# A change to a kernel

A Trainium2 kernel in raw Bass. Each change is traced through the code before it is run; then its result is given, and at the end why.

## The inputs

From the reference program:

~~~python
kernel_name = 'mk_early_fusion_d1_tok_img1024_r4_64d3b9'
~~~

The reference program's inputs, by name, type and shape:

~~~text
x: float32 [8, 512, 256, 4]
txt: float32 [8, 77, 256]
L0_tok_weight: float32 [256, 4]
L0_tok_weighted_sum: float32 [256, 256]
L0_attn_in_proj_weight: float32 [768, 256]
L0_attn_in_proj_bias: float32 [768]
L0_attn_logit_scale: float32 [16, 1, 1]
L0_attn_head_scale: float32 [16, 1, 1]
L0_attn_out_w: float32 [256, 256]
L0_attn_out_b: float32 [256]
L0_ffn_gamma1: float32 [256]
L0_ffn_Wq: float32 [256, 256]
L0_ffn_bq: float32 [256]
L0_ffn_Wdown: float32 [256, 64]
L0_ffn_bdown: float32 [64]
L0_ffn_Wup: float32 [64, 512]
L0_ffn_bup: float32 [512]
L0_ffn_Wo: float32 [256, 256]
L0_ffn_bo: float32 [256]
L0_ffn_gamma2: float32 [256]
L0_ffn_Wg: float32 [256, 8]
L0_ffn_bg: float32 [8]
L0_ffn_We: float32 [8, 256, 256]
~~~

## The kernel

This version passes the check below. Parts that the changes do not touch are left out, as marked.

~~~python
import concourse.bass as bass
from concourse import mybir
from contextlib import ExitStack
F32 = mybir.dt.float32
BF16 = mybir.dt.bfloat16
F16 = mybir.dt.float16
U32 = mybir.dt.uint32
I32 = mybir.dt.int32
ALU = mybir.AluOpType
ACT = mybir.ActivationFunctionType
AX = mybir.AxisListType
P = 128
B = 8
# ... lines 14 to 16 left out
H, HD = 16, 16
FX = D * 4
XC = FX // P
IMG_TILES = N_IMG * B // P
TOKENS = (N_IMG + N_TXT) * B
TILES = -(-TOKENS // P)
TAIL = TOKENS - (TILES - 1) * P
LAT = 64
E = 8
BIG = float(2 ** 120)
RSQRT_MAGIC = 0x5F3759DF
LN_EPS, RMS_EPS = 1e-5, 1e-6
MEAN, RS, NM, RR = range(4)
NR = MEAN
SH = 16.0
ROOT = 27.0 / 8
XB = 6
# ... lines 34 to 40 stand in the diff
NBIAS = 3 * D + D + D + D + E
BC = -(-NBIAS // P)
def wait(eng, sem, value):
    if not isinstance(value, int) or value > 0:
# ... lines 45 to 51 stand in the diff
        body(i, i % unroll)
# ... lines 53 to 59 stand in the diff
            body(i, i % unroll)
def real(i, k):
    return not isinstance(i, int) or 0 <= i + k < TILES
def build(nc, x, txt, wst_in, w_rep, in_w, logit, head, out_w, g1, wq, wd, bd, wu, bu, bv, bo, bq, bg,
          wo, g2, wg, we, biases, bscale_c, ident_c, amask_c, fmask_c, out):
    with ExitStack() as ctx, ExitStack() as phase1:
        def sb(name, shape, dt=F32, stack=ctx):
            return stack.enter_context(nc.sbuf_tensor(name, shape, dt))
        def halves(name, shape):
            return sb(name + "_h", shape, F16), sb(name + "_l", shape, F16)
        def sem(name):
            return ctx.enter_context(nc.semaphore(name))
        h_all = sb("h_all", [P, TILES, D])
        cf_all = sb("cf_all", [P, TILES, 4])
# ... lines 74 to 83 left out
        ls = sb("ls", [P, H])
        inv_ls = sb("inv_ls", [P, H])
        half_ls = sb("half_ls", [P, 2 * H])
# ... lines 87 to 96 left out
        neghalf = sb("neghalf", [P, TILES])
        root_c = [sb(f"root_c{k}", [P, 2 * H]) for k in range(3)]
# ... lines 99 to 101 left out
        kpad = sb("kpad", [P, H // 2, 4, HD])
        vaug = [sb(f"vaug{p}", [P, H, HD + 1]) for p in range(2)]
# ... lines 104 to 107 left out
        qpad = sb("qpad", [P, H, 32])
# ... lines 109 to 111 left out
        sq = sb("sq", [P, 2 * H, HD])
        ss = sb("ss", [P, 2 * H])
        half_ss = sb("half_ss", [P, 2 * H])
        shifted = sb("shifted", [P, 2 * H])
        rn = sb("rn", [P, 2 * H])
        rt = sb("rt", [P, 2 * H])
# ... lines 118 to 140 left out
        gain = {n: sb1(f"gain_{n}", [P, KC]) for n in ("head", "one", "g1", "g2")}
# ... lines 142 to 149 left out
        st1 = sb1("st1", [P, TILES, 6])
        warm = sb1("warm", [P, 1])
        bv_s = sb1("bv_s", [P, KC])
        bank = [ctx.enter_context(nc.psum_tensor(f"bank{n}", [P, 512], F32)) for n in range(8)]
        def product(dst, a_h, a_l, b_h, b_l, chunks, start=True, stop=True):
            for c in range(chunks):
                nc.tensor.matmul(dst, a_h(c), b_h(c), start=start and c == 0, stop=False)
                nc.tensor.matmul(dst, a_h(c), b_l(c), start=False, stop=False)
                last = nc.tensor.matmul(dst, a_l(c), b_h(c), start=False, stop=stop and c == chunks - 1)
            return last
        def rows_times(dst, t_h, t_l, w_h, w_l, bias=None):
            last = product(dst, lambda c: t_h[:, c, :], lambda c: t_l[:, c, :], w_h, w_l, KC, stop=bias is None)
            if bias is not None:
# ... lines 163 to 174 left out
        txt_tiles = TILES - IMG_TILES
        early = IMG_TILES - 8
# ... lines 177 to 193 left out
        pieces += [(outw, outw_h, outw_l, "head", c, slice(0, D)) for c in range(KC)]
# ... lines 195 to 205 left out
        names = ("ls_ready", "a_xn", "a_xnps", "a_xth", "a_xtl", "a_qkm", "a_vm", "a_sq", "a_qkr", "a_v", "a_ss", "a_half",
                 "a_shift", "a_guess", "a_qk", "a_qkt", "a_s", "a_max", "a_sub", "a_exp", "a_prt", "a_av", "a_rsum",
                 "a_on", "a_onps", "a_onh", "a_onl", "a_out", "a_h", "half_ready", "a_mean", "a_keep", "p_newton", "p_rn", "p_kpad", "p_bias",
                 "bvec_ps", "bvec_ready")
        (ls_ready, a_xn, a_xnps, a_xth, a_xtl, a_qkm, a_vm, a_sq, a_qkr, a_v, a_ss, a_half,
         a_shift, a_guess, a_qk, a_qkt, a_s, a_max, a_sub, a_exp, a_prt, a_av, a_rsum,
         a_on, a_onps, a_onh, a_onl, a_out, a_h, half_ready, a_mean, a_keep, p_newton, p_rn, p_kpad, p_bias,
         bvec_ps, bvec_ready) = map(sem, names)
        b_xt, b_qk, b_v, b_s, b_o, b_ot = bank[0], (bank[1], bank[7]), *bank[2:6]
        b_out = b_ot[:, D:2 * D]
        def attn_pe(pe):
# ... lines 217 to 230 left out
            def scores(pairs):
                for pair in pairs:
                    for j in range(4):
                        q = slice(32 * j, 32 * j + 32)
                        last = nc.tensor.matmul(b_s[q, pair * 64:pair * 64 + 64], q_t[q, pair, :], k_t[q, pair, :],
# ... lines 236 to 246 left out
            def scored(i):
                if real(i, 0):
                    first = isinstance(i, int) and i == 0
                    if first:
                        pe.wait_ge(a_qkt, i + 1)
                    wait(pe, a_sub, i)
                    pe.wait_ge(a_qkm, i + 1)
                    nc.tensor.matmul(b_s[:, :], am[:, 0:P], am[:, P:], start=True, stop=True,
                                     skip_group_check=True)
                    if not first:
                        settle(pe, c_in)
                        pe.wait_ge(a_qkt, i + 1)
                    scores(range(0, 4))
                    scores(range(4, 8)).then_inc(a_s, 1)
            def summed(i, p):
# ... lines 262 to 267 stand in the diff
                    rows_times(b_qk[p][:, :], *xt[p], lambda c: inw_h[:, c, 0:2 * D],
                               lambda c: inw_l[:, c, 0:2 * D], slice(0, 2 * D)).then_inc(a_qkm, 1)
                if real(i, 1):
                    pe.wait_ge(a_xtl, i + 2)
                    wait(pe, a_v, i + 1)
                    rows_times(b_v[:, 0:D], *xt[1 - p], lambda c: inw_h[:, c, 2 * D:3 * D],
                               lambda c: inw_l[:, c, 2 * D:3 * D]).then_inc(a_vm, 1)
                if real(i, 3):
                    pe.wait_ge(a_xn, i + 4)
                    wait(pe, a_xtl, i + 3)
                    for c in range(KC):
                        last = nc.tensor.transpose(b_xt[:, c * P:(c + 1) * P], xn[:, c * P:(c + 1) * P], ident[:, :])
# ... lines 280 to 288 stand in the diff
                summed(i, p)
                rows(i, p)
                turned(i)
            return body, scored, summed, rows, turned
        def attn_act(act):
            def turned(i):
                if real(i, -1):
                    act.wait_ge(a_onps, i)
                    wait(act, a_out, i - 1)
                    nc.scalar.activation(on_h[:, :, :], b_ot[:, 0:D], ACT.Copy).then_inc(a_onh, 1)
            def body(i, p, part=None):
                if real(i, 3) and part != 1:
                    settle(act, tokw_ready)
                    wait(act, a_xnps, i + 3)
                    at = bass.ds(i + 3, 1)
                    nc.scalar.activation(xn[:, :], h_all[:, at, :].squeeze(1), ACT.Identity,
                                         bias=cf_all[:, at, NM:NM + 1].squeeze(1),
                                         scale=cf_all[:, at, RS:RS + 1].squeeze(1)).then_inc(a_xn, 1)
                if part == 0:
                    return
                if real(i, 0):
                    act.wait_ge(a_sub, i + 1)
                    wait(act, a_prt, i)
                    nc.scalar.activation(pr[:, :, :], sc[:, :, :], ACT.Exp).then_inc(a_exp, 1)
                if real(i, -3):
                    settle(act, tokw_ready)
                    act.wait_ge(a_h, i - 2)
                    wait(act, a_keep, i - 3)
                    at = bass.ds(i - 3, 1)
                    hi = h_all[:, at, :].squeeze(1)
                    nc.scalar.activation(moment[:, :], hi, ACT.Copy, scale=-1.0 / (SH * D),
                                         accum_out=cf_all[:, at, MEAN:MEAN + 1].squeeze(1)).then_inc(a_mean, 1)
                    settle(act, tokw_ready)
                    act.wait_ge(a_mean, i - 2)
                    nc.scalar.activation(moment[:, :], hi, ACT.Square, bias=cf_all[:, at, MEAN:MEAN + 1].squeeze(1), scale=1.0 / SH,
                                         accum_out=cf_all[:, at, RS:RS + 1].squeeze(1)).then_inc(a_keep, 1)
                if real(i, 2):
                    act.wait_ge(a_qkm, i + 3)
                    wait(act, a_ss, i + 2)
                    nc.scalar.activation(sq[:, :, :], b_qk[p][:, :], ACT.Square, scale=1.0 / WS).then_inc(a_sq, 1)
                    wait(act, p_kpad, i + 1)
                    nc.scalar.activation(kr[p][:, :], b_qk[p][:, D:2 * D], ACT.Copy, scale=ROOT * ROOT / WS).then_inc(a_qkr, 1)
                if real(i, 1):
                    act.wait_ge(a_vm, i + 2)
                    wait(act, a_av, i)
                    nc.scalar.activation(vaug[1 - p][:, :, 0:HD], b_v[:, 0:D], ACT.Copy, scale=1.0 / WS).then_inc(a_v, 1)
                if real(i, 3):
                    act.wait_ge(a_xnps, i + 4)
                    wait(act, a_vm, i + 2)
                    nc.scalar.activation(xt[1 - p][0][:, :, :], b_xt[:, 0:D], ACT.Copy).then_inc(a_xth, 1)
                if part != 2:
                    turned(i)
            return body, turned
        def attn_dve(dve):
            s3 = b_s[:, :].rearrange("p (h m) -> p h m", h=H)
            o3 = b_o[:, 0:H * 17].rearrange("p (h d) -> p h d", d=17)
            def added(j):
                settle(dve, tokw_ready)
                dve.wait_ge(a_out, j + 1)
                dve.wait_ge(p_bias, j + 1)
                hj = h_all[:, bass.ds(j, 1), :].squeeze(1)
                nc.vector.scalar_tensor_tensor(out=hj, in0=b_out, scalar=1.0 / WS, in1=hj,
                                               op0=ALU.mult, op1=ALU.add).then_inc(a_h, 1)
# ... lines 352 to 355 left out
            def divided(i):
                if real(i, -1):
                    dve.wait_ge(a_rsum, i)
                    wait(dve, a_onps, i - 1)
                    nc.vector.tensor_tensor(on[:, :, :], o3[:, :, 0:HD], rsum[:, :].unsqueeze(2).to_broadcast([P, H, HD]),
                                            ALU.mult).then_inc(a_on, 1)
            def body(i, p, part=None):
                early = part is None
                if real(i, 0):
                    dve.wait_ge(a_s, i + 1)
                    nc.vector.tensor_reduce(smax[:, :], s3, AX.X, ALU.max).then_inc(a_max, 1)
                if real(i, 0):
                    dve.wait_ge(a_max, i + 1)
# ... lines 369 to 382 stand in the diff
                if not early and part != 2:
                    divisor(i)
                if part != 2:
                    divided(i)
                if real(i, 1):
                    dve.wait_ge(a_qkr, i + 2)
                    dve.wait_ge(p_rn, i + 2)
                    nc.vector.tensor_tensor(qn[:, :, :], b_qk[1 - p][:, 0:D].rearrange("p (h d) -> p h d", d=HD),
                                            rn[:, 0:H].unsqueeze(2).to_broadcast([P, H, HD]),
                                            ALU.mult).then_inc(a_qk, 1)
# ... lines 393 to 408 left out
                if real(i, 3):
                    dve.wait_ge(a_xth, i + 4)
                    nc.vector.tensor_tensor(xt[1 - p][1][:, :, :], b_xt[:, 0:D], xt[1 - p][0][:, :, :],
                                            ALU.subtract).then_inc(a_xtl, 1)
            return body, divisor, divided, added
        def attn_pool(pool):
            def body(i, p):
                if real(i, 2):
                    n = 9 * (i + 2)
                    k = 0
                    def step(op, last=False):
                        nonlocal k
                        k += 1
                        op.then_inc(p_rn if last else p_newton, 1)
                        if not last:
                            pool.wait_ge(p_newton, n + k)
                    pool.wait_ge(a_guess, i + 3)
                    step(nc.gpsimd.tensor_tensor(rt[:, :], rn[:, :], rn[:, :], ALU.mult))
                    step(nc.gpsimd.tensor_tensor(rt[:, :], rt[:, :], half_ss[:, :], ALU.mult))
                    step(nc.gpsimd.tensor_tensor(rt[:, :], rt[:, :], root_c[0][:, :], ALU.subtract))
                    step(nc.gpsimd.tensor_tensor(rt[:, :], rt[:, :], rt[:, :], ALU.mult))
                    step(nc.gpsimd.tensor_tensor(rt[:, :], rt[:, :], root_c[1][:, :], ALU.add))
                    step(nc.gpsimd.tensor_tensor(rn[:, :], rn[:, :], rt[:, :], ALU.mult))
                    step(nc.gpsimd.tensor_tensor(rt[:, :], rn[:, :], rn[:, :], ALU.mult))
                    step(nc.gpsimd.tensor_tensor(rt[:, :], rt[:, :], half_ss[:, :], ALU.mult))
                    step(nc.gpsimd.tensor_tensor(rt[:, :], root_c[2][:, :], rt[:, :], ALU.subtract))
                    step(nc.gpsimd.tensor_tensor(rn[:, :], rn[:, :], rt[:, :], ALU.mult), last=True)
                    raw = kr[p]
                    settle(pool, consts_ready)
                    pool.wait_ge(a_qkr, i + 3)
                    pool.wait_ge(p_rn, i + 3)
                    wait(pool, a_qkt, i + 2)
                    nc.gpsimd.tensor_tensor(kpad[:, :, 0:4:3, :], raw[:, :].rearrange("p (a s d) -> p a s d", s=2, d=HD),
                                            rn[:, H:].rearrange("p (a s) -> p a s", s=2).unsqueeze(3).to_broadcast([P, 8, 2, HD]),
                                            ALU.mult).then_inc(p_kpad, 1)
                if real(i, 1):
                    if isinstance(i, int) and i == -1:
                        pool.wait_ge(bvec_ready, 1)
                    settle(pool, consts_ready)
                    pool.wait_ge(a_xn, i + 2)
                    hi = h_all[:, bass.ds(i + 1, 1), :].squeeze(1)
                    nc.gpsimd.tensor_tensor(hi, hi, bvec[:, :], ALU.add).then_inc(p_bias, 1)
            return body
        with nc.Block() as block:
            @block.sync
            def _(sp):
# ... lines 455 to 465 left out
                full = TILES - 1 - IMG_TILES
                sp.wait_ge(txt_zero, 1)
                load(txt_in, (h_all[:, IMG_TILES:TILES - 1, :], txt[0:full * P, :].rearrange("(n p) f -> p n f", p=P)),
                     (h_all[0:TAIL, TILES - 1, :], txt[full * P:full * P + TAIL, :]))
                for i in range(4, IMG_TILES):
# ... lines 471 to 475 left out
                    if i == 5:
                        load(wa_in, (inw[:, :, :], in_w.rearrange("(c p) n -> p c n", p=P)),
                             (outw[:, :, :], out_w.rearrange("(c p) n -> p c n", p=P)), (headw[:, :], head))
                    if i == 7:
                        load(b_in, (bv_s[:, :], bv), (bo_s[:, :], bo.unsqueeze(0).to_broadcast([P, D])),
                             (bq_s[:, :], bq.unsqueeze(0).to_broadcast([P, D])),
                             (bg_s[:, :], bg.unsqueeze(0).to_broadcast([P, E])), (bias_f[:, :], biases),
                             (bias_s[:, :], bscale_c), (ls[:, :], logit.unsqueeze(0).to_broadcast([P, H])))
# ... lines 484 to 490 left out
                    if i == 11:
                        load(c_in, (ident[:, :], ident_c), (am_f[:, :], amask_c), (fm_f[:, :], fmask_c))
# ... lines 493 to 501 left out
            def _(act):
# ... lines 503 to 512 left out
                def piece(n):
                    w, w_h, _, of, c, part = pieces[n]
# ... lines 515 to 522 left out
                    nc.scalar.activation(w_h[:, c, part], w[:, c, part], ACT.Identity,
                                         scale=gain[of][:, c:c + 1]).then_inc(w_hi, 1)
# ... lines 525 to 554 left out
            def _(pool):
                nc.gpsimd.memset(h_all[96:128, TILES - 1, :], 0.0).then_inc(txt_zero, 1)
# ... lines 557 to 566 left out
                nc.gpsimd.memset(qpad[:, :, :], 0.0)
# ... lines 568 to 576 left out
                coefficients(pool, IMG_TILES, TILES)
                pool.wait_ge(wa_in, 16 * 3)
                nc.gpsimd.tensor_scalar(gain["head"][:, :], headw[:, :], WS, None, ALU.mult).then_inc(gains_ready, 1)
# ... lines 580 to 583 left out
                nc.gpsimd.tensor_tensor(bv_l[:, :, :], wide, bv_h[:, :, :], ALU.subtract).then_inc(bv_ready, 1)
# ... lines 585 to 590 left out
                for lo in range(0, early, 8):
                    coefficients(pool, lo, lo + 8)
                attn_pool(pool)(-2, 0)
            @block.vector
            def _(dve):
                def low(i):
                    dve.wait_ge(hi_ready, i + 1)
                    nc.vector.tensor_tensor(x_t[i % XT][1][:, :, :], xbuf[i % XB][:, :, :], x_t[i % XT][0][:, :, :],
                                            ALU.subtract).then_inc(lo_ready, 1)
# ... lines 600 to 605 left out
                def weight_low(d):
                    dve.wait_ge(tokw_hi, d + 1)
                    nc.vector.tensor_tensor(tokw_l[:, 2 * d:2 * d + 2, :], tokw[:, 2 * d:2 * d + 2, :],
                                            tokw_h[:, 2 * d:2 * d + 2, :], ALU.subtract).then_inc(tokw_ready, 1)
# ... lines 610 to 621 left out
                def piece(n):
                    w, w_h, w_l, of, c, part = pieces[n]
                    dve.wait_ge(w_hi, n + 1 if n < 14 else n + 2)
                    nc.vector.scalar_tensor_tensor(out=w_l[:, c, part], in0=w[:, c, part], scalar=gain[of][:, c:c + 1],
                                                   in1=w_h[:, c, part], op0=ALU.mult, op1=ALU.subtract).then_inc(w_lo, 1)
                def biases_split():
# ... lines 628 to 635 left out
                    for k in range(3):
                        nc.vector.tensor_copy(bias_p[k][:, :], bias_l[k][:, :]).then_inc(parts_ready, 1)
                        dve.wait_ge(parts_ready, k + 1)
                        if k < 2:
                            linked(nc.vector.tensor_tensor(bias_l[k + 1][:, :], bias_l[k][:, :], bias_p[k][:, :], ALU.subtract))
# ... lines 641 to 645 left out
                low(0)
# ... lines 647 to 651 left out
                for i in range(1, IMG_TILES):
                    low(i)
# ... lines 654 to 659 left out
                    if i == LS_AT + 1:
                        nc.vector.memset(half_ls[:, H:2 * H], 0.5)
                        dve.wait_ge(ls_ready, 1)
                        nc.vector.tensor_scalar(half_ls[:, 0:H], inv_ls[:, :], 0.5 * WS * WS, None, ALU.mult).then_inc(half_ready, 1)
                    if i == BVEC_AT + 4:
                        dve.wait_ge(half_ready, 1)
                        dve.wait_ge(bvec_ps, 1)
                        nc.vector.tensor_scalar(bvec[:, :], bank[7][:, 0:D], 1.0 / WS, None, ALU.mult).then_inc(bvec_ready, 1)
# ... lines 668 to 673 left out
                    if i == WU_AT:
                        dve.wait_ge(w_hi, 15)
                        nc.vector.tensor_tensor(wu_c[LAT:P, :], wu_s[LAT:P, :], wu_t[LAT:P, :], ALU.subtract)
                        nc.vector.tensor_tensor(bu_l[LAT:LAT + 2, :], bu_s[LAT:LAT + 2, :], bu_h[LAT:LAT + 2, :],
                                                ALU.subtract).then_inc(bu_ready, 1)
# ... lines 679 to 709 left out
        qn = sb("qn", [P, H, HD])
# ... lines 711 to 716 left out
        rsum = sb("rsum", [P, H])
        on = sb("on", [P, H, HD])
        on_h, on_l = halves("on_t", [P, KC, P])
        frsum = sb("frsum", [P, H])
        fon = sb("fon", [P, H, HD])
# ... lines 722 to 724 left out
        cf = sb("cf", [P, 4])
        vtmp = sb("vtmp", [P, 1])
        var4 = sb("var4", [P, AHEAD])
        ms = sb("ms", [P, 1])
        mse = sb("mse", [P, 1])
        ms2 = sb("ms2", [P, 1])
        x1 = sb("x1", [P, D])
        x1b = sb("x1b", [P, D])
        hn = [sb(f"hn{p}", [P, D]) for p in range(2)]
        hn_h, hn_l = halves("hn_t", [P, KC, P])
# ... lines 735 to 741 stand in the diff
        junk = sb("junk", [P, D])
        ss2 = sb("ss2", [P, 1])
        t2 = sb("t2", [P, 1])
        r2 = [sb(f"r2_{p}", [P, 1]) for p in range(2)]
        logits = sb("logits", [P, E])
        h2_t = [halves(f"h2_t{p}", [P, KC, P]) for p in range(2)]
        gmax = sb("gmax", [P, 1])
        gexp = sb("gexp", [P, E])
        gsum = sb("gsum", [P, 1])
        grec = sb("grec", [P, 1])
# ... lines 752 to 756 left out
        def first_coefficients(pool, part):
            wide = [P, AHEAD]
            mean, rs, nm, rr = (cf_all[:, 0:AHEAD, k:k + 1].squeeze(2) for k in (MEAN, RS, NM, RR))
            if part == 0:
                pool.wait_ge(a_keep, AHEAD)
                nc.gpsimd.tensor_copy(var4[:, :], rs).then_inc(p_mv, AHEAD)
                pool.wait_ge(p_mv, AHEAD)
                nc.gpsimd.tensor_tensor(rr, var4[:, :], ln_eps[:, :].to_broadcast(wide), ALU.add).then_inc(p_var, AHEAD)
                pool.wait_ge(p_var, AHEAD)
                nc.gpsimd.tensor_tensor(rs, rr, neghalf[:, 0:AHEAD], ALU.pow).then_inc(p_rs, AHEAD)
            if part == 1:
                pool.wait_ge(p_rs, AHEAD)
                nc.gpsimd.tensor_tensor(rr, var4[:, :], rs, ALU.mult)
                nc.gpsimd.tensor_scalar(nm, mean, SH, None, ALU.mult).then_inc(p_ms, AHEAD)
                pool.wait_ge(p_ms, AHEAD)
                nc.gpsimd.tensor_tensor(nm, nm, rs, ALU.mult)
                nc.gpsimd.tensor_tensor(rr, rr, rs, ALU.mult).then_inc(p_mse, AHEAD)
            if part == 2:
                pool.wait_ge(p_mse, AHEAD)
                nc.gpsimd.tensor_tensor(var4[:, :], rr, rms_eps[:, :].to_broadcast(wide), ALU.add).then_inc(p_rms, AHEAD)
                pool.wait_ge(p_rms, AHEAD)
                nc.gpsimd.tensor_tensor(rr, var4[:, :], neghalf[:, 0:AHEAD], ALU.pow).then_inc(p_rr, AHEAD)
            if part == 3:
                pool.wait_ge(p_rr, AHEAD)
                nc.gpsimd.tensor_tensor(cf_all[:, 0:AHEAD, NR:NR + 1].squeeze(2), rr, nm, ALU.mult)
                nc.gpsimd.tensor_tensor(rr, rr, rs, ALU.mult).then_inc(p_all, AHEAD)
        def ffn_coefficients(pool, j):
            at = bass.ds(j, 1)
            if isinstance(j, int) and j == AHEAD:
# ... lines 786 to 807 left out
        names = ("f_hn", "p_hnl", "hn_in", "f_q", "f_down", "f_lat", "f_qraw", "f_qpad", "f_kv", "f_kvt", "f_qt",
                 "f_s", "f_max", "f_sub", "f_exp", "f_prt", "f_av", "f_of", "f_rsum", "f_on", "f_onps", "f_onh", "f_onl",
                 "f_wo", "f_x2", "f_ss2", "f_logit", "f_h2ps", "f_h2h", "f_h2l", "f_gate", "f_gmax", "f_gexp", "f_grec",
                 "f_gmul", "f_we", "f_comb", "f_acc", "f_x1", "p_x1", "p_hx2", "p_t2", "p_r2", "p_latl", "out_done")
        (f_hn, p_hnl, hn_in, f_q, f_down, f_lat, f_qraw, f_qpad, f_kv, f_kvt, f_qt,
         f_s, f_max, f_sub, f_exp, f_prt, f_av, f_of, f_rsum, f_on, f_onps, f_onh, f_onl,
         f_wo, f_x2, f_ss2, f_logit, f_h2ps, f_h2h, f_h2l, f_gate, f_gmax, f_gexp, f_grec,
         f_gmul, f_we, f_comb, f_acc, f_x1, p_x1, p_hx2, p_t2, p_r2, p_latl, out_done) = map(sem, names)
        b_q, b_s3, b_o3, b_turn, b_we, b_hn, b_kv = bank[0], bank[1], bank[2], bank[3], bank[4:6], bank[6], bank[7]
        b_down, b_gate, b_wo = b_kv[:, 0:P], b_hn[:, D:D + E], b_hn[:, 0:D]
        EP = 2
        STEPS = E // EP
        def ffn_pe(pe):
            a_body, a_scored, a_summed, a_rows, a_turned = attn_pe(pe)
            def experts(i, p, s):
                if real(i, -2):
                    wait(pe, f_comb, (i - 2) * STEPS + s - 1)
                    if isinstance(i, int) and i == 2 and s == 1:
                        pe.wait_ge(a_h, TILES)
                    rows_times(b_we[s % 2][:, :], *h2_t[p], lambda c: we_h[:, c, s * EP:(s + 1) * EP, :],
                               lambda c: we_l[:, c, s * EP:(s + 1) * EP, :]).then_inc(f_we, 1)
            def scores(pairs):
                for pair in pairs:
# ... lines 831 to 838 stand in the diff
                for pair in pairs:
                    for j in range(4):
                        q = slice(32 * j, 32 * j + 32)
                        last = nc.tensor.matmul(b_o3[q, pair * 32:pair * 32 + 32], v48[p][q, pair, 16:48],
                                                fpr_t[q, pair, :], start=True, stop=True)
                return last
            def scored(i):
                if real(i, 0):
                    pe.wait_ge(f_qt, i + 1)
                    nc.tensor.matmul(b_s3[:, :], fm[:, 0:P], fm[:, P:], start=True, stop=True,
# ... lines 849 to 855 left out
            def turned(i):
                if real(i, -1):
                    pe.wait_ge(f_on, i)
                    wait(pe, f_h2l, i - 1)
                    if isinstance(i, int) and i == 1:
                        pe.wait_ge(a_sub, TILES)
# ... lines 862 to 866 left out
            def asked(i):
                if real(i, 1):
                    pe.wait_ge(hn_in, 32 * (i + 2))
                    wait(pe, f_qraw, i + 1)
                    if isinstance(i, int) and i == -1:
                        pe.wait_ge(a_xtl, TILES)
                    rows_times(b_q[:, 0:D], hn_h, hn_l, lambda c: wq_h[:, c, :],
                               lambda c: wq_l[:, c, :]).then_inc(f_q, 1)
            def down(i):
                if real(i, 1):
                    wait(pe, f_kvt, i + 1)
# ... lines 878 to 884 left out
            def up(i):
                if real(i, 1):
                    pe.wait_ge(p_latl, i + 2)
                    wait(pe, f_kvt, i + 1)
                    nc.tensor.matmul(b_kv[:, :], lat_h[:, :], wu_c[:, :], start=True, stop=False)
                    nc.tensor.matmul(b_kv[:, :], lat_l[:, :], wu_b[:, :], start=False, stop=True).then_inc(f_kv, 1)
            def summed(i, p):
                if real(i, 0):
                    settle(pe, c_in)
                    pe.wait_ge(f_prt, i + 1)
                    wait(pe, f_of, i)
                    if isinstance(i, int) and i == 0:
                        pe.wait_ge(a_v, TILES)
# ... lines 898 to 904 left out
            def body(i, p):
                scored(i)
                gated(i, p)
                turned(i)
                asked(i)
                experts(i, p, 0)
                down(i)
                experts(i, p, 1)
                projected(i)
                up(i)
                summed(i, p)
                experts(i, p, 2)
                turned_x2(i)
                experts(i, p, 3)
            def join(i):
                p, t = i % 2, i - JOIN
# ... lines 921 to 967 left out
            return body, join
        def ffn_act(act):
# ... lines 970 to 1005 left out
            def first(i):
# ... lines 1007 to 1020 left out
            def rows(i, p):
                if real(i, 3):
                    settle(act, ls_ready)
                    wait(act, p_hnl, i + 2)
                    wait(act, hn_in, 32 * (i + 2))
                    act.wait_ge(p_all, i + 4)
                    at = bass.ds(i + 3, 1)
                    for rows in (hn[1 - p], hn_r[1 - p][0]):
                        last = nc.scalar.activation(rows[:, :], h_all[:, at, :].squeeze(1), ACT.Identity,
                                                    bias=cf_all[:, at, NR:NR + 1].squeeze(1),
                                                    scale=cf_all[:, at, RR:RR + 1].squeeze(1))
                    last.then_inc(f_hn, 1)
            def body(i, p):
                turned(i)
                asked(i)
                powers(i)
                gated(i)
                down(i)
                squares(i)
                first(i)
                turned_x2(i, p)
# ... lines 1042 to 1055 stand in the diff
                    a_body(i, p, 2)
                    powers(t)
                    first(t)
                    a_turned(i)
                    rows(t, 0)
                elif t == 1:
                    turned(t)
                    asked(t)
                    down(t)
                    powers(t)
                    a_body(i, p, 2)
                    squares(t)
                    first(t)
                    a_turned(i)
                    turned_x2(t, 1)
                    rows(t, 1)
                elif t == 2:
# ... lines 1073 to 1079 left out
                    first(t)
                    turned_x2(t, 0)
                    rows(t, 0)
                else:
                    a_body(i, p)
            return body, join
        def ffn_dve(dve):
# ... lines 1087 to 1106 left out
            def body(i, p, between=None):
# ... lines 1108 to 1117 left out
                if real(i, 0):
                    dve.wait_ge(f_max, i + 1)
                    wait(dve, f_exp, i)
                    nc.vector.tensor_tensor(sc[:, :, :], s3, smax[:, :].unsqueeze(2).to_broadcast([P, 16, 32]),
                                            ALU.subtract).then_inc(f_sub, 1)
# ... lines 1123 to 1126 left out
                if real(i, -1):
                    dve.wait_ge(f_onh, i)
                    nc.vector.tensor_tensor(fon_l[:, :, :], b_turn[:, 0:D], fon_h[:, :, :], ALU.subtract).then_inc(f_onl, 1)
# ... lines 1130 to 1132 left out
                    wait(dve, f_av, i)
                    nc.vector.transpose(fpr_t[:, :, :], pr[:, :, :]).then_inc(f_prt, 1)
                if between:
                    between()
                if real(i, -2):
                    dve.wait_ge(f_gexp, i - 1)
                    nc.vector.reciprocal(grec[:, :], gsum[:, :]).then_inc(f_grec, 1)
                    dve.wait_ge(f_grec, i - 1)
                    nc.vector.scalar_tensor_tensor(out=gate[p][:, :], in0=gexp[:, :], scalar=r2[p][:, :],
                                                   in1=grec[:, :].to_broadcast([P, E]), op0=ALU.mult,
                                                   op1=ALU.mult).then_inc(f_gmul, 1)
# ... lines 1144 to 1150 stand in the diff
                    dve.wait_ge(p_x1, i)
                    wait(dve, p_hx2, i - 1)
                    wait(dve, f_ss2, i - 1)
                    wait(dve, f_h2ps, i - 1)
                    nc.vector.scalar_tensor_tensor(out=x2[:, :], in0=b_wo, scalar=1.0 / WS, in1=x1b[:, :],
                                                   op0=ALU.mult, op1=ALU.add).then_inc(f_x2, 1)
# ... lines 1157 to 1171 stand in the diff
                    nc.vector.reciprocal(frsum[:, :], of[:, :, HD:HD + 1]).then_inc(f_rsum, 1)
                if real(i, -1):
                    dve.wait_ge(f_h2h, i)
                    nc.vector.tensor_tensor(h2_t[1 - p][1][:, :, :], b_turn[:, 0:D], h2_t[1 - p][0][:, :, :],
                                            ALU.subtract).then_inc(f_h2l, 1)
                combine(i, p, 5)
                if real(i, 0):
                    dve.wait_ge(f_rsum, i + 1)
                    wait(dve, f_onps, i)
                    nc.vector.tensor_tensor(fon[:, :, :], of[:, :, 0:HD], frsum[:, :].unsqueeze(2).to_broadcast([P, H, HD]),
                                            ALU.mult).then_inc(f_on, 1)
            def join(i):
                p, t = i % 2, i - JOIN
# ... lines 1185 to 1187 left out
                if t == -1:
                    a_body(i, p, 1)
                    body(t, 1)
                elif t in (0, 1):
                    a_body(i, p, 2)
                    body(t, t, divide)
                elif t == 2:
                    a_body(i, p, 2)
                    body(t, 0, lambda: a_added(TILES - 1))
                else:
# ... lines 1198 to 1204 stand in the diff
                    nc.gpsimd.tensor_tensor(qpad[:, :, 0:HD], qraw[:, :].rearrange("p (h d) -> p h d", d=HD),
                                            bq_s[:, :].rearrange("p (h d) -> p h d", d=HD), ALU.add).then_inc(f_qpad, 1)
                if real(i, 1):
                    pool.wait_ge(f_lat, i + 2)
                    wait(pool, f_kv, i + 1)
                    nc.gpsimd.tensor_tensor(lat_l[0:LAT, :], lat[:, :], lat_h[0:LAT, :], ALU.subtract).then_inc(p_latl, 1)
                if real(i, -1):
                    pool.wait_ge(f_ss2, i)
                    nc.gpsimd.tensor_tensor(t2[:, :], ss2[:, :], rms_ws[:, :], ALU.add).then_inc(p_t2, 1)
                    pool.wait_ge(p_t2, i)
                    wait(pool, f_gmul, i - 2)
                    nc.gpsimd.tensor_tensor(r2[1 - p][:, :], t2[:, :], neghalf[:, 0:1], ALU.pow).then_inc(p_r2, 1)
                    settle(pool, consts_ready)
                    wait(pool, f_acc, (i - 3) * STEPS + 1)
                    nc.gpsimd.tensor_tensor(hx2[1 - p][:, :], h_all[:, bass.ds(i - 1, 1), :].squeeze(1), x2[:, :],
                                            ALU.add).then_inc(p_hx2, 1)
                if real(i, 0):
# ... lines 1222 to 1239 stand in the diff
                tiles_in_order(act, turn, 3, 3, last_ahead=4, start=-1, tail=join)
                tiles_in_order(act, body, 2, 3, start=3)
            @block.vector
            def _(dve):
                turn, (body, join) = attn_dve(dve)[0], ffn_dve(dve)
                tiles_in_order(dve, turn, 2, 3, last_ahead=4, start=-1, tail=join)
                tiles_in_order(dve, body, 3, 3, start=3)
# ... lines 1247 to 1260 stand in the diff
            def _(sp):
                for i in range(TILES + 4):
                    if i < TILES:
                        sp.wait_ge(f_hn, i + 1)
                        wait(sp, f_down, i)
                        sp.dma_start_transpose(hn_h[:, :, :], hn_r[i % 2][0][:, :]).then_inc(hn_in, 16)
                        sp.wait_ge(p_hnl, i + 1)
                        sp.dma_start_transpose(hn_l[:, :, :], hn_r[i % 2][1][:, :]).then_inc(hn_in, 16)
                    if i >= 4:
                        at = (i - 4) * P
                        rows = min(P, TOKENS - at)
                        sp.wait_ge(f_comb, (i - 3) * STEPS)
                        sp.dma_start(out[at:at + rows, :], res[0:rows, :]).then_inc(out_done, 16)
                sp.wait_ge(out_done, TILES * 16)
def kernel(**inputs):
# ... lines 1276 to 1279 left out
    def rows(t):
        return np.ascontiguousarray(np.swapaxes(t, 0, 1)).reshape(t.shape[0] * t.shape[1], -1)
# ... lines 1282 to 1284 left out
    def mask(group, of_row, of_column):
        k = np.arange(group)[:, None]
        return np.concatenate([(of_row(p) == k), (of_column(c) != k) * -BIG], axis=1).astype(np.float32)
    arrays = {
        "x": np.transpose(a["x"], (1, 0, 3, 2)).reshape(IMG_TILES, P, XC, P).transpose(0, 3, 2, 1).reshape(IMG_TILES * P, FX),
        "txt": rows(a["txt"]),
        "wst_in": a["L0_tok_weighted_sum"].T.reshape(2, P, D).transpose(1, 0, 2),
        "w_rep": a["L0_tok_weight"].T.reshape(4 * D),
        "in_w": a["L0_attn_in_proj_weight"].T,
        "logit": a["L0_attn_logit_scale"].reshape(H),
        "head": columns(np.repeat(a["L0_attn_head_scale"].reshape(H), HD)),
        "out_w": a["L0_attn_out_w"].T,
        "g1": columns(a["L0_ffn_gamma1"]), "wq": a["L0_ffn_Wq"],
        "wd": np.concatenate([a["L0_ffn_Wdown"]] * 2, axis=1), "bd": a["L0_ffn_bdown"], "wu": a["L0_ffn_Wup"], "bu": a["L0_ffn_bup"],
# ... lines 1299 to 1305 stand in the diff
        "bscale_c": np.where(np.arange(P * BC) < NBIAS - E, WS, 1).astype(np.float32).reshape(P, BC),
    }
    nc = bacc.Bacc("TRN2", target_bir_lowering=False, num_devices=1)
    put, args = {}, {}
    for name, v in arrays.items():
        put[f"in_{name}"] = np.ascontiguousarray(v)
        args[name] = nc.dram_tensor(f"in_{name}", v.shape, mybir.dt.from_np(v.dtype), kind="ExternalInput").ap()
    out = nc.dram_tensor("out", (TOKENS, D), F32, kind="ExternalOutput").ap()
    build(nc, out=out, **args)
    r = run_bass_kernel_spmd(nc, [put], core_ids=[0])
    got = r.results[0]["out"].reshape(N_IMG + N_TXT, B, D)
    return np.ascontiguousarray(np.swapaxes(got, 0, 1))
~~~

## The check

Each version is built for the chip and then run in the instruction-level simulator with its race detector on. The run must end, and the outputs must be finite and agree with the reference within bounds. A version can fail by a data race, a semaphore race, a deadlock, NaN or inf, wrong values, a read of memory that it has not written, or a refusal by the build. The simulator fills memory that was never written with NaN and refuses most reads of bytes that still belong to an earlier tile.

## Change 1, to the kernel above

~~~diff
--- before.py
+++ after.py
@@ -34,7 +34,6 @@
 XT = 3
 MIX = 4
 MIX0 = 3
-HEAD = range(TILES - 4, TILES + 2)
 JOIN = TILES - 1
 AHEAD = 4
 WS = 256.0
@@ -45,7 +44,7 @@
         eng.wait_ge(sem, value)
 def settle(eng, sem):
     eng.wait_ge(sem, 1)
-def tiles_in_order(eng, body, back, ahead, unroll=2, last_ahead=None, start=None, tail=None):
+def tiles_in_order(eng, body, back, ahead, unroll=2, last_ahead=None, start=None, tail=None, end=None):
     first = -(-(back + 1) // unroll) * unroll
     turns = (TILES - (last_ahead or ahead) - first) // unroll
     for i in range(-ahead if start is None else start, first):
@@ -53,7 +52,7 @@
     with eng.Fori(first // unroll, first // unroll + turns) as g:
         for p in range(unroll):
             body(g * unroll + p, p)
-    for i in range(first + unroll * turns, TILES + back):
+    for i in range(first + unroll * turns, end or TILES + back):
         if tail:
             tail(i)
         else:
@@ -262,6 +261,8 @@
                 sums(i, p, 0)
                 sums(i, p, 1)
             def rows(i, p):
+                if isinstance(i, int) and i == 1:
+                    pe.wait_ge(bvec_ready, 1)
                 if real(i, 2):
                     pe.wait_ge(a_xtl, i + 3)
                     wait(pe, a_qk, i + 1)
@@ -280,9 +281,6 @@
                     last.then_inc(a_xnps, 1)
                 if real(i, -2):
                     pe.wait_ge(a_onl, i - 1)
-                    wait(pe, a_h, i - 2)
-                    if isinstance(i, int) and i == 2:
-                        pe.wait_ge(bvec_ready, 1)
                     rows_times(b_out, on_h, on_l, lambda c: outw_h[:, c, :], lambda c: outw_l[:, c, :]).then_inc(a_out, 1)
             def body(i, p):
                 scored(i)
@@ -369,14 +367,14 @@
                     wait(dve, a_exp, i)
                     nc.vector.tensor_tensor(sc[:, :, :], s3, smax[:, :].unsqueeze(2).to_broadcast([P, H, 32]),
                                             ALU.subtract).then_inc(a_sub, 1)
+                if real(i, -3):
+                    added(i - 3)
                 if real(i, -2):
                     dve.wait_ge(a_onh, i - 1)
                     wait(dve, a_out, i - 2)
                     nc.vector.tensor_tensor(on_l[:, :, :], b_ot[:, 0:D], on_h[:, :, :], ALU.subtract).then_inc(a_onl, 1)
                 if early:
                     divisor(i)
-                if real(i, -3):
-                    added(i - 3)
                 if real(i, 0):
                     dve.wait_ge(a_exp, i + 1)
                     nc.vector.transpose(pr_t[p][:, :, :], pr[:, :, :]).then_inc(a_prt, 1)
@@ -735,7 +733,7 @@
         hn_r = [halves(f"hn_r{p}", [P, D]) for p in range(2)]
         fpr_t = sb("fpr_t", [P, H, 32])
         fq_t = sb("fq_t", [P, 32, H])
-        kv_t = sb("kv_t", [P, 32, 16])
+        kv_t = sb("kv_t", [P, H, 32])
         of = sb("of", [P, H, 32])
         x2 = sb("x2", [P, D])
         hx2 = [sb(f"hx2_{p}", [P, D]) for p in range(2)]
@@ -831,8 +829,8 @@
                     for j in range(4):
                         q = slice(32 * j, 32 * j + 32)
                         last = nc.tensor.matmul(b_s3[q, pair * 32:pair * 32 + 32],
-                                                fq_t[q, :, pair],
-                                                kv_t[q, :, pair],
+                                                fq_t[q, 2 * pair:2 * pair + 2, :].rearrange("r t h -> r (t h)"),
+                                                kv_t[q, :, 2 * pair:2 * pair + 2],
                                                 start=False, stop=True, skip_group_check=True)
                 return last
             def sums(pairs, p):
@@ -1042,14 +1040,13 @@
                 rows(i, p)
             def join(i):
                 p, t = i % 2, i - JOIN
-                if t in (-3, -2):
+                if t in (-4, -3, -2):
                     a_body(i, p)
-                    rows(t, p)
+                    rows(t + 1, 1 - p)
                 elif t == -1:
                     asked(t)
                     down(t)
                     a_body(i, p)
-                    rows(t, 1)
                 elif t == 0:
                     asked(t)
                     down(t)
@@ -1144,7 +1141,7 @@
                 combine(i, p, 0)
                 if real(i, 1):
                     dve.wait_ge(f_qpad, i + 2)
-                    nc.vector.transpose(fq_t[:, :, :].rearrange("r (h t) p -> r h (t p)", t=2), qpad[:, :, :])
+                    nc.vector.transpose(fq_t[:, :, :].rearrange("r t h -> r h t"), qpad[:, :, :])
                 combine(i, p, 1)
                 if real(i, -1):
                     dve.wait_ge(f_wo, i)
@@ -1157,15 +1154,15 @@
                 combine(i, p, 2)
                 if real(i, 1):
                     dve.wait_ge(f_kv, i + 2)
-                    nc.vector.transpose(kv_t[:, :, :].rearrange("r n p -> r (n p)"), b_kv[:, :]).then_inc(f_kvt, 1)
+                    nc.vector.transpose(kv_t[:, :, :], b_kv[:, :]).then_inc(f_kvt, 1)
                 combine(i, p, 3)
                 if real(i, 1):
                     dve.wait_ge(f_kvt, i + 2)
                     nc.vector.transpose(v48[1 - p][:, :, 0:32],
-                                        kv_t[:, :, :].rearrange("r n p -> r p n")).then_inc(f_qt, 1)
+                                        kv_t[:, :, :].rearrange("r g (p t) -> r p g t", t=2)).then_inc(f_qt, 1)
                 if real(i, 0):
                     dve.wait_ge(f_av, i + 1)
-                    nc.vector.transpose(of[:, :, :], b_o3[:, :].rearrange("r (p h t) -> r h t p", h=H, t=2)).then_inc(f_of, 1)
+                    nc.vector.transpose(of[:, :, :], b_o3[:, :].rearrange("r (t h) -> r h t", h=H)).then_inc(f_of, 1)
                 combine(i, p, 4)
                 if real(i, 0):
                     dve.wait_ge(f_of, i + 1)
@@ -1198,7 +1195,11 @@
                     a_body(i, p)
             return body, join
         def ffn_pool(pool):
-            def body(i, p):
+            def low(i, p):
+                if real(i, 3):
+                    pool.wait_ge(f_hn, i + 4)
+                    nc.gpsimd.tensor_tensor(hn_r[1 - p][1][:, :], hn[1 - p][:, :], hn_r[1 - p][0][:, :], ALU.subtract).then_inc(p_hnl, 1)
+            def body(i, p, early=None):
                 if real(i, 1):
                     pool.wait_ge(f_qraw, i + 2)
                     wait(pool, f_qt, i + 1)
@@ -1222,18 +1223,17 @@
                     pool.wait_ge(f_x1, i + 1)
                     wait(pool, f_x2, i)
                     nc.gpsimd.tensor_tensor(x1b[:, :], x1[:, :], bo_s[:, :], ALU.add).then_inc(p_x1, 1)
-                if real(i, 3):
-                    pool.wait_ge(f_hn, i + 4)
-                    nc.gpsimd.tensor_tensor(hn_r[1 - p][1][:, :], hn[1 - p][:, :], hn_r[1 - p][0][:, :], ALU.subtract).then_inc(p_hnl, 1)
+                if early is None:
+                    low(i, p)
                 if real(i, AHEAD) and real(i, 0):
                     ffn_coefficients(pool, i + AHEAD)
-            return body
+            return body, low
         with nc.Block() as block:
             @block.tensor
             def _(pe):
                 turn, (body, join) = attn_pe(pe)[0], ffn_pe(pe)
-                tiles_in_order(pe, turn, 3, 3, last_ahead=4, start=-1, tail=join)
-                tiles_in_order(pe, body, 2, 3, start=3)
+                tiles_in_order(pe, turn, 1, 3, start=-1, tail=join, end=TILES + 2)
+                tiles_in_order(pe, body, 2, 1, start=3)
             @block.scalar
             def _(act):
                 turn, (body, join) = attn_act(act)[0], ffn_act(act)
@@ -1247,14 +1247,18 @@
             @block.gpsimd
             def _(pool):
                 coefficients(pool, early, IMG_TILES)
-                body, head = attn_pool(pool), ffn_pool(pool)
+                body, (head, low) = attn_pool(pool), ffn_pool(pool)
                 def tail(i):
-                    body(i, i % 2)
-                    if HEAD[0] - 4 <= i < HEAD[0]:
-                        first_coefficients(pool, i - HEAD[0] + 4)
-                    if i in HEAD:
-                        turn = i - HEAD[0] - 3
-                        head(turn, turn % 2)
+                    p, t = i % 2, i - JOIN
+                    if t in (-3, -2, -1):
+                        low(t, p)
+                    body(i, p)
+                    if t < -4:
+                        first_coefficients(pool, t + 8)
+                    if t == -1:
+                        head(t, p, True)
+                    if t in (0, 1, 2):
+                        head(t, p)
                 tiles_in_order(pool, body, 3, 3, start=-1, last_ahead=8, tail=tail)
                 tiles_in_order(pool, head, 2, 3, last_ahead=AHEAD, start=3)
             @block.sync
@@ -1299,7 +1303,7 @@
         "wo": a["L0_ffn_Wo"], "g2": columns(a["L0_ffn_gamma2"]),
         "wg": a["L0_ffn_Wg"], "we": a["L0_ffn_We"],
         "ident_c": np.eye(P, dtype=np.float32),
-        "amask_c": mask(4, lambda n: n % 32 // B, lambda n: n % 32 // B), "fmask_c": mask(2, lambda n: n % 2, lambda n: n % 2),
+        "amask_c": mask(4, lambda n: n % 32 // B, lambda n: n % 32 // B), "fmask_c": mask(2, lambda n: n % 32 // 16, lambda n: n % 2),
         "bv": columns(a["L0_attn_in_proj_bias"][2 * D:]), "bo": a["L0_ffn_bo"], "bq": a["L0_ffn_bq"], "bg": a["L0_ffn_bg"],
         "biases": np.concatenate([a["L0_attn_in_proj_bias"], a["L0_attn_out_b"], a["L0_ffn_bq"], a["L0_ffn_bo"], a["L0_ffn_bg"],
                                   np.zeros(P * BC - NBIAS, np.float32)]).reshape(P, BC),
~~~

### Trace

1. Hunks in order.
 - `HEAD` is removed and `tiles_in_order` gains `end`.
 - PE `rows` waits `bvec_ready` at i == 1. The projection in `turned` loses `wait(pe, a_h, i - 2)` and its `bvec_ready` wait. Bank 5 (`b_ot`, with `b_out` in columns D:2D) is touched.
 - DVE `added(i - 3)` moves ahead of the `on_l` subtract.
 - `kv_t` becomes [P, H, 32]; the layouts of `fq_t`, `kv_t`, `v48` and `of` change, and `fmask_c` follows.
 - ACT `join` shifts `rows` one turn earlier.
 - Pool `low` is split out, and `tail` is rewritten.
 - PE loops get new bounds.

2. Does `b_out` lose its write-after-read guard? At PE turn i the projection is of tile i-2, and its predecessor i-3 must have been read by `added(i-3)`. PE waits `a_onl >= i-1`. The DVE issues that increment in turn i, for tile i-2 (count i-1). After the move, `added(i - 3)` sits just before it on the same queue. VectorE is strict FIFO, and a later op's completion follows the earlier's, so `a_onl` at i-1 means `a_h` at i-2. The race detector's view of same-engine order is the remaining matter: the kernel elsewhere leaves the DVE's `fq_t` transpose without an increment, and PE reads `fq_t` after waiting for `f_qt`, which a later DVE op raises, so a later op's increment stands for the earlier op too. This closes for regular turns.

3. Does the moved `added` deadlock? It waits `a_out >= j+1` with j = i-3, so i-2: the projection issued in PE turn i-1. That depends on `a_onl` i-2 from DVE turn i-1, which is earlier. It also waits `p_bias >= i-2`, the pool body at turn i-4. No cycle appears. In the DVE join at t == 2 (i = TILES+1), `a_body(i, p, 2)` runs `added(TILES-2)`, and `between` runs `a_added(TILES-1)`. That last one needs the projection of tile TILES-1, PE turn TILES+1, which `end=TILES + 2` includes.

4. The removed `bvec_ready` wait in `turned` at i == 2 concerns bank 7, which holds the bias product `bank[7][:, 0:D]` and is also `b_qk[1]`. The new wait is in `rows` at i == 1, whose p = 1 product writes `b_qk[1]` for tile 3. Tile 1 is written by turn i == -1 with p = 1. PE starts at -1 in the old code also, `start=-1`, and tile-1 setup lies in lines left out. For i == -1, `rows` writes `b_qk[-1 % 2]` = `b_qk[1]` = bank 7, with tile 1. The bvec product is issued by PE in a left-out line, as is whatever precedes turn -1. In the old code, neither rows(-1) nor rows(0) waited `bvec_ready`; the first wait stood at turned(2), after rows(2). So if bank 7 needs guarding at -1, the old code did so by something other than this wait. The new wait comes earlier than the old (turn 1 before turn 2), so nothing is lost. If the bvec product itself sits in turn 1 or 2 of PE, the early wait could hang. The DVE produces `bvec_ready` in its prologue at `BVEC_AT + 4` before attention, and the pool waits for it at i == -1, so it is needed before `p_bias` 1. Product and evacuation are both in the prologue, so no hang.

5. PE loop bounds. First loop: back=1, ahead=3, unroll 2. `first = -(-2//2)*2 = 2`. Prologue -1..1, turns = (TILES-3-2)//2. The old one had back=3, first=4, last_ahead=4, turns=(TILES-8)//2. The Fori now starts at 2, so i == 2 becomes a register value. In body, `real(i, -2)` is true for non-int i, and at 2 `i-2 = 0` holds. `wait(pe, ...)` with register values near 0: the lowest value at i = 2 is i-1 = 1, and a wait for at least 0 would pass too. Python `isinstance(i,int) and i==2` tests are gone from the printed attention part. Is any i-3 used on PE attention? `a_h` i-2 was removed; back=1 with real(i,-2): first register turn i=2, tile 0 exists, so it is correct.

6. The upper end of that loop. `real(i, 3)` in a register turn needs i+3 < TILES. The last register turn is 2+2*turns-1 <= TILES-4, so i+3 <= TILES-1. It closes. The tail starts at 2+2*turns: TILES-3 or TILES-4. With TILES odd, TILES-5 is even, so the tail starts at TILES-3; with TILES even it starts at TILES-4. `join` takes t = i-JOIN = i-TILES+1, so from t = -2 or -3. PE join's branches are left out; its early turns would presumably be attention only. IMG_TILES = N_IMG*8/128 is unseen.

7. Second PE loop: `tiles_in_order(pe, body, 2, 1, start=3)`. `first = 4`, prologue turn 3, turns=(TILES-1-4)//2, tail to TILES+2. Inside, `real(i,1)` needs i+1<TILES: last register turn <= TILES-2. It closes. FFN PE body uses offsets 1, 0, -1, -2 in the printed lines; hn transposes moved to SP DMA, so no +3.

8. PE first loop `end` TILES+2 means last i = TILES+1, t = 2. That hands FFN tiles t = 0,1,2 to join and body from 3. Old bound was TILES+3, thus t up to 3, where t = 3 in join and body start 3 would overlap unless empty. ACT and DVE keep ends: ACT back 3, tail to TILES+2 (t=3), whose else branch is `a_body(TILES+2, p)`, with `real(i,-3)` at tile TILES-1: the `moment` statistics for the last tile. That is ACT attention work at t = 3, after `join(2)`, before body(3). It waits `a_h >= TILES`, which DVE yields in join t == 2. For DVE, `tiles_in_order(dve, turn, 2, ...)` ends at t = 2. Consistent.

9. ACT `rows` shift. The hn tile written at FFN turn t is t+3. Old: t in -3,-2 gives tiles 0,1, t=-1 tile 2, then t=0 tile 3. New: t = -4,-3,-2 call `rows(t+1, 1-p)`: turns -3,-2,-1, tiles 0,1,2; then `rows(0,0)` at t = 0. Parity: old p = i%2 with hn[1-p]. At t=-3 old p = (JOIN-3)%2, new at t=-4 passes 1-(JOIN-4)%2 = (JOIN-3)%2, as before. For old t=-1, 1 was passed literally; new t=-2 passes 1-(JOIN-2)%2 = (JOIN-1)%2, which equals 1 only when JOIN is even, i.e. TILES odd. SP uses `hn_r[i % 2]` with tile 0 in hn_r[0]: 1-p = 0 needs p = 1 at turn -3, so JOIN even also was required by the old code. It closes with TILES odd, and step 6's tail starts at t = -2.

10. ACT tail start. ACT uses back=3, last_ahead=4: first=4, turns=(TILES-8)//2; TILES odd gives tail start TILES-5 = t -4. So t = -4 is reached. `rows` at t=-4 waits `p_all >= i+4` with i=-3 → 1, then 2, 3.

11. Pool: body back 3, last_ahead=8, first 4, turns=(TILES-12)//2 = (TILES-13)/2 for odd TILES; tail starts at 4+TILES-13 = TILES-9, t = -8. `if t < -4: first_coefficients(t + 8)` gives parts 0..3 at t=-8..-5. Old: HEAD[0]=TILES-4 is t=-3, parts at t = -7..-4. Part 0 waits `a_keep >= 4`; tile 3's keep comes at ACT turn 6, needing only early turns if TILES-9 >= 6ish. Text and image sizes with early loops of 8 suggest large TILES. `low` at t = -3,-2,-1 is low(t,p): tiles 0,1,2, with p = (JOIN-3)%2 = 1 writing hn_r[0]; matches. `f_hn` for tile 0 comes from ACT t=-4, tile 1 t=-3, tile 2 t=-2: each one turn before. Then `head(t,p)` at 0 runs low(0): tile 3, f_hn 4 from ACT rows(0,0).

12. Old pool: HEAD t=-3..2 mapped to turn = i-HEAD[0]-3 = t: -3..2, head(-3), head(-2) only had low parts and `real(i,1)` at -1. New head(-1, early=True) covers tile 0's `f_qraw` path. `ffn_coefficients` needs real(i,0), so starts at 0. No part dropped. Is low(-1) before body at t=-1 a hang? It waits `f_hn >= 3`, ACT t=-2 final op, which waits `p_hnl >= 2` (low(-2), pool t=-2 start) and `hn_in >= 64`. SP: hn_in 64 needs tile 1's low transpose, which waits `f_down`: `wait(sp, f_down, i)` with i=1 needs f_down 1, produced by PE `down(-1)`.

13. Follow that. ACT `rows(-1)` (tile 2), `wait(act, hn_in, 32*(i+2))` = 32, not 64. So tile 0 transposes only: SP needs `f_hn` 1 and `p_hnl` 1; `f_down` 0. `p_hnl` 2 is pool t=-2 start, needing f_hn 2 from ACT t=-3, whose rows(-2) waits p_hnl 1 from pool t=-3 start and needs f_hn 1 from ACT t=-4. Each wait points backward; the pool at t=-2 waits before its body, and ACT t=-3 finishes needing pool work from turn -3 and attention work from the same and prior turns. No cycle.

14. FFN layout. `qpad[P,H,32]` flat transpose in 32-blocks: block h, r = lane d, t = row. `fq_t` [P,32,H] view "r h t" stores element (t row, h). Stationary for pair: `fq_t[q, 2pair:2pair+2, :]` gives columns m = t*16+h, tokens 2pair, 2pair+1. The rearrange merges contiguous t,h: 32 columns. `kv_t[P,H,32]` flat: block g of kv columns 32g.., lane r, token n. Moving `kv_t[q,:,2pair:2pair+2]` is [32,16,2], columns (g, t): c = 2g+t. Rows r pair with q's d; `qpad` upper half is zero, so v rows in lanes 16..31 drop. `fmask`: row token m%32//16 against column c%2. Both match.

15. `v48` [.., 32 cols]: transposes blocks of kv_t viewed r p g t: for pair p, block columns (g,t), 32 entries, giving lane 2g+t = key column c, values r. Input element stride: g step 32, t 1, p step 2; the view is 4-D with partition, legal range. Output v48[:, p, 0:32]. Keys on lanes match `fpr_t` lanes after transposing `pr` (row m = t*16+h, key c): `fpr_t[q,pair,:]` lane c, columns m. `b_o3` rows are v dims, columns pair*32 + t*16+h = token*16+h, so `(t h)` with h=16, t=32 whole tokens: `r h t`, and block h transposes to token lanes with d. Matches.

16. `kv_t` element count 16*32 equals the old 512, and `v48`'s 48-slice is unchanged.

17. Forecast. No fault stands in the printed lines. The riskiest change is the dropped `a_h` wait before the `b_out` write, closed by `added` preceding the `a_onl` increment in DVE order, and at join turns the same `a_body` code. PE join's left-out lines and DVE's join part 2 remain the residual risk. A pass is expected.

Verdict before the run: it passes the check (chance of passing: 77 in 100).

### Result

The version failed with a data race.

~~~text
PsumBankConflict: PSUM bank conflict (core 0): DVE READ(bank5) and the earlier Activation READ(bank5) both use PSUM bank 5, partitions 0-31, and nothing orders them: the earlier instruction is Activation instruction #127 and engine DVE is only synchronized with Activation instructions through #126.
Prior Instruction I-4115 : ACT Activation wait:S[a_out]>=1 out=[dt.float16@on_t_h_set:[[256, 128], [1, 256]]] in=[dt.float32@bank5_set:[[512, 128], [1, 256]], 0, 1, 0] func=ActivationFunctionType.Copy  update:S[a_onh]++1
Current Instruction I-4931 : DVE TensorScalarPtr wait:S[p_bias]>=1 out=[dt.float32@h_all_set:[[9472, 128], [1, 256]]] in=[dt.float32@bank5_set+256:[[512, 128], [1, 256]], 0.00390625, dt.float32@h_all_set:[[9472, 128], [1, 256]]] op0=AluOpType.mult reverse0=False op1=AluOpType.add reverse1=False apply_transpose=False is_tensor_scalar_addr=False is_scalar_tensor_tensor=True is_tensor_tensor_scan=False negate_second_output=False  update:S[a_h]++1
~~~

## Trying a fix

The message names two reads of PSUM bank 5, partitions 0-31. The earlier is Activation's `on_h` copy from `b_ot[:, 0:D]`; its `a_out` >= 1 marks `turned(2)`, which raises `a_onh` to 2. The current one is `added(0)` in DVE turn 3, reading `b_out` after `a_out` >= 1 and `p_bias` >= 1. Neither count covers that copy. Before the change, `dve.wait_ge(a_onh, i - 1)`, here 2, preceded `added(i - 3)`; moving `added` ahead of the `on_l` block lost it. Every turn has this slip. The repair must supply that wait before `added`, yet leave `added` before the `on_l` subtract, because PE, without its `a_h` wait, now relies on `a_onl` for both reads. Hoisting the wait does so; moving `added` back would not.

~~~diff
--- before.py
+++ after.py
@@ -368,8 +368,9 @@
                     nc.vector.tensor_tensor(sc[:, :, :], s3, smax[:, :].unsqueeze(2).to_broadcast([P, H, 32]),
                                             ALU.subtract).then_inc(a_sub, 1)
+                if real(i, -2):
+                    dve.wait_ge(a_onh, i - 1)
                 if real(i, -3):
                     added(i - 3)
                 if real(i, -2):
-                    dve.wait_ge(a_onh, i - 1)
                     wait(dve, a_out, i - 2)
                     nc.vector.tensor_tensor(on_l[:, :, :], b_ot[:, 0:D], on_h[:, :, :], ALU.subtract).then_inc(a_onl, 1)
~~~

In turn i the DVE now waits for Activation's copy of tile i-2 before either of its bank 5 reads, and that copy follows the transposes counted by `a_onps`. The same wait stood at this place before the change, so a new deadlock is unlikely. `a_onl` still follows `added`. The risk is a second fault hidden by this early stop, in the reordered tail, the `bvec_ready` wait or the new FFN layout, whose arithmetic agrees in the printed lines. Chance of passing: 84 in 100.

The patched version passed the check.

The run confirms the hoisted `a_onh` wait under this check; it was not run on a chip. The patch cures the race and adds no order beyond what the case needs. It gives up only the overlap of `added` with ACT's copy. "Every turn has this slip" is too wide: `added(i - 3)` stands under `real(i, -3)`, so turns before 3 have none. The tail and FFN layout hunks were not tested alone.

## Why change 1 failed

The rule that two engines may not use one bank and quadrant unordered, reads included, comes from the message and from the Trainium skill's PSUM page. That page measured a ScalarE read with a VectorE read, also at disjoint columns, raising the error with wrong data. On a chip the run could therefore do the same if the two reads overlap (not run).

Before the change, the wait in front of the `on_l` subtract protected the later `added` too, since both stand on one queue.

The trace in hindsight. Step 2 went wrong. It examined the move only as a write-after-read question between PE's projection and `added`, and closed with "This closes for regular turns." It never asked which other engine uses bank 5 while `added` runs. Step 3 listed `a_out` and `p_bias` as waits of `added`, but used them only to look for a deadlock. Step 17 then named the dropped `a_h` wait as riskiest, closed it with the PE argument again, and said wrongly that no fault stands in the printed lines.

The printed code showed the gap: `b_out = b_ot[:, D:2 * D]`, ACT's `turned` reading `b_ot[:, 0:D]` after `wait(act, a_out, i - 1)`, and `dve.wait_ge(a_onh, i - 1)` now standing below `added(i - 3)`. The part of step 2 that puts `added` ahead of the `a_onl` increment holds, and the patched version keeps that order.

Smaller slips did not change the outcome. Steps 1 and 4 place the projection and the old `bvec_ready` wait in PE's `turned`, but the line numbers put both at the end of `rows`. Steps 12 and 13 read `wait(act, p_hnl, i + 2)` one too high: `rows(-1)` waits for 1 and `rows(-2)` for nothing, so the real waits are weaker than those found free of a cycle.

To carry over. When an instruction that reads PSUM is moved above a wait on the same queue, list every other engine that uses that bank in the same 32-partition quadrant, at any columns and for reads too. Check that each earlier access is covered by the waits still ahead of the moved instruction, and that each later access waits in its turn for the moved one.
